# A change to a kernel

A Trainium2 kernel in raw Bass. Each change is traced through the code before it is run; then its result is given, and at the end why.

## The inputs

From the reference program:

~~~python
kernel_name = 'mk_decoder_postln_d1_seqx_r8_10b8e0'
~~~

The reference program's inputs, by name, type and shape:

~~~text
x: float32 [16, 128, 256]
ctx_512: float32 [16, 128, 64]
L0_attn_W_in: float32 [9248, 256]
L0_attn_conv_w: float32 [512, 1, 4]
L0_attn_conv_b: float32 [512]
L0_attn_A_log: float32 [32]
L0_attn_D_param: float32 [512]
L0_attn_dt_bias: float32 [32]
L0_attn_W_out: float32 [256, 512]
L0_ffn_gate: float32 [8, 256]
L0_ffn_expert_bias: float32 [8]
L0_ffn_w1: float32 [8, 128, 256]
L0_ffn_w2: float32 [8, 256, 128]
L0_ffn_w3: float32 [8, 128, 256]
L0_ffn_shared_w1: float32 [128, 256]
L0_ffn_shared_w2: float32 [256, 128]
L0_ffn_shared_w3: float32 [128, 256]
~~~

## The kernel

This version passes the check below. Parts that the changes do not touch are left out, as marked.

~~~python
from contextlib import ExitStack
import concourse.bass as bass
from concourse import mybir
ALU = mybir.AluOpType
ACT = mybir.ActivationFunctionType
AX = mybir.AxisListType
F32 = mybir.dt.float32
F32R = mybir.dt.float32r
F16 = mybir.dt.float16
BF16 = mybir.dt.bfloat16
P = 128
BATCH, L, DM, DCTX = 16, 128, 256, 64
KT = DM // P
H, HD, NST = 32, 16, 128
DI = H * HD
GROUPS = DI // P
SLOTS = H // GROUPS
TB = 4
TOK = BATCH // TB * L
NB = BATCH // TB
STEPS = GROUPS * TB
CHUNKS = 1 + SLOTS
NEVER = -1e30
EXPERTS = 8
EPS = 1e-5
W_SCALE = 16.0
def makers(nc, ctx):
    names = {}
    def sb(name, shape, dt):
        return ctx.enter_context(nc.sbuf_tensor(name, shape, dt))
    def ps(name, shape, dt=F32):
        return ctx.enter_context(nc.psum_tensor(name, shape, dt))
    def sem(name):
        if name not in names:
            names[name] = ctx.enter_context(nc.semaphore(name))
        return names[name]
    return sb, ps, sem
def build(nc, io):
    with ExitStack() as ctx:
        sb, ps, sem = makers(nc, ctx)
        acc = sb("acc", [P, BATCH, DM], F32)
        moments = [sb("mean_var1", [P, BATCH, 2], F32), sb("rstd1", [P, BATCH], F32), sb("expo1", [P, BATCH], F32)]
        heads = {"q_rows": sb("q_rows", [P, BATCH, 2, 4, L], F16), "k_rows": sb("k_rows", [P, BATCH, 2, 4, L], F16),
                 "q_parts": sb("q_parts", [P, 2, 8, 4, 32], F16), "ident": sb("ident", [P, P], F32), "ident16": sb("ident16", [P, P], F16)}
        mixer(nc, io, acc, moments, heads)
        w_up, w_gate, w_down = (sb(n, [P, EXPERTS * 2 * P], BF16) for n in ("w_up", "w_gate", "w_down"))
        small = {"ident": heads["ident"], "router": sb("router", [P, KT, 32], F32), "ebias": sb("ebias", [P, EXPERTS], F32),
                 "earlier": sb("earlier", [P, EXPERTS], F32), "s_up": sb("s_up", [P, 2, KT, P], F32), "s_down": sb("s_down", [P, DM], F32)}
# ... lines 49 to 55 left out
def mixer(nc, io, acc, moments, heads):
    with ExitStack() as ctx:
        sb, ps, sem = makers(nc, ctx)
        xt_hi = sb("xt_hi", [P, KT, TB, TOK], F16)
        xt_lo = sb("xt_lo", [P, KT, TB, TOK], F16)
        w_raw = sb("w_raw", [P, CHUNKS, KT, 2 * P], F32)
        w_hi = sb("w_hi", [P, CHUNKS, KT, 2 * P], F16)
        w_lo = sb("w_lo", [P, CHUNKS, KT, 2 * P], F16)
        wdt = sb("wdt", [P, KT, H], F32)
        wo_parts = sb("wo_parts", [P, 2, GROUPS, DM], F16)
        cw = sb("cw", [P, GROUPS, 5], F32)
        dskip = sb("dskip", [P, GROUPS], F32)
        dtb = sb("dtb", [P, 2], F32)
        q_rows, k_rows, q_parts, ident, ident16 = (heads[n] for n in ("q_rows", "k_rows", "q_parts", "ident", "ident16"))
        early = q_rows[:].rearrange("p b t g n -> p (b t g n)").bitcast(F32)
        dz = early[:, 0:4 * TOK].rearrange("p (i n) -> p i n", n=TOK)
        wo = early[:, 4 * TOK:6 * TOK].rearrange("p (g m) -> p g m", g=GROUPS)
        ones = early[:, 6 * TOK:7 * TOK]
        xt_raw = early[:, 8 * TOK:16 * TOK].rearrange("p (t k n) -> p t k n", t=TB, k=KT)
# ... lines 75 to 79 left out
        cum_t = sb("cum_t", [P, NB, TB * H], F32)
        conv_h = sb("conv_h", [P, NB, L], F32)
        th_gate = sb("th_gate", [P, TOK], F32)
        th_val = sb("th_val", [P, TOK], F32)
        gate2 = sb("gate2", [P, 2, TOK], F32)
        val_t = sb("val_t", [P, TOK], F32)
        val_pad = sb("val_pad", [P, 2, NB, 4, 2 * HD], F32)
        skip = sb("skip", [P, TOK], F32)
        y_parts = sb("y_parts", [P, 2, TOK], F16)
        rate = sb("rate", [P, 2], F32)
        late = w_raw[:].rearrange("p c k n -> p (c k n)")[0:2 * DCTX // 2, :]
        ctx_t = late[:, 0:BATCH * L].rearrange("p (i n) -> p i n", n=L)
# ... lines 92 to 110 stand in the diff
                eng.wait_ge(sem("conv_step"), 4 * m + 4)
            elif was == "gate":
                eng.wait_ge(sem("gate_silu"), m + 2)
            elif was[0] == "B":
# ... lines 115 to 124 stand in the diff
        cum_d = nc.dram_tensor("cum_scratch", (TB, NB * H, L), F32, kind="Internal").ap()
        def grp_prev(n):
            return ((n + STEPS - 1) // TB) % GROUPS
        def tb_prev(n):
            return (n + STEPS - 1) % TB
# ... lines 130 to 144 stand in the diff
            def load_rows(tb, quad, par):
                src = cum_d[bass.ds(tb, 1)].rearrange("t (b h) n -> (t b) h n", h=H)[:, bass.ds(4 * quad, 4), :]
                sp.dma_start(rows[:, par].rearrange("p b q n -> p b (q n)"),
                             src.rearrange("b q n -> b (q n)").partition_broadcast(P)).then_inc(sem(f"rows{par}"), 16)
# ... lines 149 to 160 stand in the diff
                sp.wait_ge(sem("mixed"), 8 * n + 4 * par + 1)
                load_rows(tb, grp * 2 + par, par)
            def load_keys(half, kvs):
                for kv in kvs:
                    for j, part in enumerate((0, 0, 1)):
                        r = 32 * j + 8 * kv
                        src = ctx_parts[32 * half + 8 * kv:32 * half + 8 * kv + 8, part]
                        sp.dma_start(k_rows[r:r + 8, 8 * half:8 * half + 8, :, kv, :].rearrange("d b t n -> d (b t) n"), src).then_inc(sem("k_load"), 16)
            with sp.Fori(0, GROUPS - 1) as g:
                next_rows(g * TB + 1, 0)
                next_rows(g * TB + 1, 1)
                for c in range(CHUNKS):
                    sp.wait_ge(sem("w_ready"), CHUNKS * g + c + 1)
                    sp.dma_start(w_raw[:, c].rearrange("p k n -> p (k n)"),
                                 io["w_in"][bass.ds(g + 1, 1), :, c].rearrange("g p k n -> (g p) (k n)")).then_inc(chunk_loaded(c), 16)
# ... lines 176 to 179 left out
            sp.wait_ge(sem("w_ready"), CHUNKS * GROUPS)
            sp.dma_start(ctx_t, io["ctx_t"]).then_inc(sem("in_ctx"), 16)
            sp.dma_start(ident16[:], io["ident16"]).then_inc(sem("in_ctx"), 16)
            next_rows(n + 1, 0)
            sp.wait_ge(sem("k_zero"), TB)
            for kv in range(4):
                sp.dma_start(k_rows[96 + 8 * kv:97 + 8 * kv, :, :, kv, :], io["ones16"]).then_inc(sem("k_load"), 16)
            next_rows(n + 1, 1)
            sp.wait_ge(sem("ctx_split"), 2)
# ... lines 189 to 196 left out
            sp.wait_ge(sem("k_load"), 16 * 28)
        @block.gpsimd
        def _(pool):
            def lo_part(g, c):
                pool.wait_ge(sem("w_hi"), CHUNKS * g + c + 1)
                nc.gpsimd.tensor_tensor(w_lo[:, c], w_raw[:, c], w_hi[:, c], ALU.subtract).then_inc(sem("w_ready"), 1)
            nc.gpsimd.memset(ones, 1.0).then_inc(sem("ones"), 1)
            nc.gpsimd.memset(val_pad[:], 0.0).then_inc(sem("zeroed"), 1)
            never = nc.gpsimd.to_reg(NEVER)
# ... lines 206 to 212 stand in the diff
                pool.wait_ge(sem(f"rows{par}"), 16 * n + 16)
                for q in range(4):
                    own = cum_t[:, :, bass.ds(tb * H + 4 * quad + q, 1)].broadcast_to([P, NB, L])
                    nc.gpsimd.tensor_tensor(rows[:, par, :, q], rows[:, par, :, q], own, ALU.subtract).then_inc(sem("since"), 1)
                    if q > 0:
                        causal(n, par, q - 1)
                    if q in chunks:
                        lo_part(0, chunks[q])
                causal(n, par, 3)
            def causal(n, par, q):
                pool.wait_ge(sem("since"), 8 * n + 4 * par + q + 1)
                pool.sem_inc(sem("apart_pool"), 1)
                nc.gpsimd.affine_select(rows[:, par, :, q], rows[:, par, :, q], [[0, NB], [1, L]], ALU.is_ge, never,
                                        base=0, channel_multiplier=-1).then_inc(sem("exponent"), 1)
            def inverse_root(t):
# ... lines 228 to 247 stand in the diff
                lo_part(g + 1, 1)
                exponents(n, 1)
                lo_part(g + 1, 2)
                lo_part(g + 1, 3)
# ... lines 252 to 260 stand in the diff
                    exponents(g * TB + t, 1)
                    exponents(g * TB + t + 1, 0)
                refill(g)
            pool.wait_ge(sem("in_x"), 32)
            def split_q(b):
# ... lines 266 to 268 left out
                split_query(nc, acc, q_parts, b, b % 2, 0).then_inc(sem("q_split"), 1)
                pool.wait_ge(sem("q_split"), 2 * b + 1)
                split_query(nc, acc, q_parts, b, b % 2, 1).then_inc(sem("q_split"), 1)
# ... lines 272 to 282 left out
            nc.gpsimd.tensor_tensor(ctx_parts[:, 1], ctx_t, ctx_parts[:, 0], ALU.subtract).then_inc(sem("ctx_split"), 1)
# ... lines 284 to 292 left out
            exponents(n + 3, 0)
            split_q(4)
            split_q(5)
            exponents(n + 3, 1)
            split_q(6)
            split_q(7)
            inverse_root(2)
            for b in range(8, BATCH - NB):
                split_q(b)
# ... lines 302 to 310 stand in the diff
            def hi_part(g, c, first=False):
                act.wait_ge(chunk_loaded(c), (16 * g + 16) * (1 if c < 3 else 2))
                if not first:
                    if c == 0:
# ... lines 315 to 324 stand in the diff
                nc.scalar.activation(dz[:, 2, s], dz[:, 1, s], ACT.Exp, scale=-1.0).then_inc(sem("dt_log"), 1)
                act.wait_ge(sem("dt_log"), done + 2)
# ... lines 327 to 336 stand in the diff
                act.wait_ge(sem("out_mm"), 2 * n + 1)
                nc.scalar.copy(y_parts[:, 0], skip[:]).then_inc(sem("y_hi"), 1)
            def decays(n, e):
                par = e // 4
                act.wait_ge(sem("exponent"), 8 * n + e + 1)
                nc.scalar.activation(rows[:, par, :, e % 4], rows[:, par, :, e % 4], ACT.Exp).then_inc(sem("decay_exp"), 1)
            def evac_b(n, s):
                act.wait_ge(sem("b_proj"), 8 * n + s + 1)
                act.wait_ge(sem("score_mm"), 8 * n + s + 1)
                nc.scalar.copy(bt[:, s % 2, 0], bank[f"B{s}"][:]).then_inc(sem("b_hi"), 1)
            def evac_c(n, s):
                act.wait_ge(sem("c_proj"), 8 * n + s + 1)
# ... lines 349 to 398 stand in the diff
                    hi_part(refill, 1)
                evac_c(n, 1)
                decays(n, 1)
                evac_b(n, 2)
                evac_c(n, 2)
                decays(n, 2)
                evac_b(n, 3)
                decays(n, 3)
                evac_c(n, 3)
                if refill is not None:
                    hi_part(refill, 2)
                    hi_part(refill, 3)
                for s in range(4, SLOTS):
                    evac_b(n, s)
                    if refill is not None:
                        hi_part(refill, s)
                    evac_c(n, s)
                    decays(n, s)
                    if s - 4 < len(queries):
                        evac_q(queries[s - 4])
                if refill is not None:
                    hi_part(refill, SLOTS)
# ... lines 421 to 439 left out
        def _(dve):
            dve.sem_inc(sem("gate_silu"), 1)
            dve.sem_inc(sem("val_silu"), 1)
            for name, n in (("b_evac", 1), ("c_evac", 2), ("mixed", 5), ("val_pad", 1), ("skip_add", 1), ("gated", 1), ("y_lo", 1), ("acc_add", 2)):
                dve.sem_inc(sem(name), n)
            def split_x(t):
                dve.wait_ge(sem("xt_hi"), t + 1)
                nc.vector.tensor_tensor(xt_lo[:, :, t, :], xt_raw[:, t], xt_hi[:, :, t, :], ALU.subtract).then_inc(sem("xt_lo"), 1)
            def sums(t):
                s = slice(t * L, t * L + L)
                nc.vector.tensor_tensor_scan(dz[:, 0, s], ones[:, s], dz[:, 3, s], 0.0, ALU.mult, ALU.add).then_inc(sem("dt_cum"), 1)
            def sums_turned(t0, t1):
                dve.wait_ge(sem("cum_turned"), t1)
# ... lines 453 to 460 stand in the diff
                dve.wait_ge(sem("dt_z"), 1 + 2 * (done > 0))
                nc.vector.tensor_scalar(dz[:, 0, s], dz[:, 0, s], 0.0, rate[:, 1:2], ALU.max, ALU.mult).then_inc(sem("dt_z"), 1)
            def rates(s, done):
                dve.wait_ge(sem("dt_log"), done + 3)
                dve.wait_ge(sem("dt_z"), 2 + 2 * (done > 0))
                nc.vector.scalar_tensor_tensor(out=dz[:, 3, s], in0=dz[:, 3, s], scalar=rate[:, 1:2], in1=dz[:, 0, s],
# ... lines 467 to 482 stand in the diff
                par = (s // 4) % 2
                dve.wait_ge(sem("score_mm"), m + 2)
                dve.wait_ge(sem("decay_exp"), 8 * n + s + 3)
                if s in (0, 4):
                    dve.wait_ge(sem("y_mm"), 2 * n + par + 1)
                nc.vector.tensor_tensor(mt[:, par, s % 4].rearrange("p (b n) -> p b n", b=NB), pscore[(s + 1) % 2][:].rearrange("p (b n) -> p b n", b=NB),
                                        rows[:, par, :, s % 4], ALU.mult).then_inc(sem("mixed"), 1)
            def add_skip(n):
                dve.wait_ge(sem("y_mm"), 2 * n + 2)
                nc.vector.scalar_tensor_tensor(out=skip[:], in0=val_t[:], scalar=dskip[:, bass.ds(grp_prev(n), 1)], in1=py[:],
                                               op0=ALU.mult, op1=ALU.add).then_inc(sem("skip_add"), 1)
            def gate_y(n):
                dve.wait_ge(sem("skip_add"), n + 1)
                nc.vector.scalar_tensor_tensor(out=skip[:], in0=skip[:], scalar=0.5 / W_SCALE ** 3, in1=gate2[:, bass.ds((n + 1) % 2, 1), :].rearrange("p o n -> p (o n)"),
                                               op0=ALU.mult, op1=ALU.mult).then_inc(sem("gated"), 1)
            def low_y(n):
                dve.wait_ge(sem("y_hi"), n + 1)
                nc.vector.tensor_tensor(y_parts[:, 1], skip[:], y_parts[:, 0], ALU.subtract).then_inc(sem("y_lo"), 1)
# ... lines 501 to 503 left out
                dve.wait_ge(sem("in_x"), 32)
                dve.wait_ge(sem("out_mm"), 2 * n + half + 2)
                nc.vector.tensor_tensor(a, bank[f"O{half}"][:].rearrange("p (b m) -> p b m", b=2), a, ALU.add).then_inc(sem("acc_add"), 1)
            def low_b(n, s):
                dve.wait_ge(sem("b_hi"), 8 * n + s + 1)
                nc.vector.tensor_tensor(bt[:, s % 2, 1], bank[f"B{s}"][:], bt[:, s % 2, 0], ALU.subtract).then_inc(sem("b_evac"), 1)
            def low_c(n, s):
                dve.wait_ge(sem("c_hi"), 8 * n + s + 1)
                nc.vector.tensor_tensor(ct[:, s % 2, 1], bank[f"C{s}"][:], ct[:, s % 2, 0], ALU.subtract).then_inc(sem("c_evac"), 1)
# ... lines 513 to 516 left out
            def convolve(n, k):
# ... lines 518 to 520 left out
                    dve.wait_ge(sem("val_proj"), n + 1)
                    nc.vector.tensor_scalar(conv_h[:], v, cw[:, bass.ds(g, 1), 3], cw[:, bass.ds(g, 1), 4], ALU.mult, ALU.add).then_inc(sem("conv_step"), 1)
                else:
                    dve.wait_ge(sem("conv_step"), 4 * n + k)
                    nc.vector.scalar_tensor_tensor(out=conv_h[:, :, k:], in0=v[:, :, :L - k], scalar=cw[:, bass.ds(g, 1), 3 - k],
                                                   in1=conv_h[:, :, k:], op0=ALU.mult, op1=ALU.add).then_inc(sem("conv_step"), 1)
            def gate_silu(n):
                dve.wait_ge(sem("gate_tanh"), n + 1)
                nc.vector.scalar_tensor_tensor(out=gate2[:, bass.ds(n % 2, 1), :].rearrange("p o n -> p (o n)"), in0=th_gate[:], scalar=1.0, in1=bank["gate"][:],
                                               op0=ALU.add, op1=ALU.mult).then_inc(sem("gate_silu"), 1)
            def val_silu(n):
                dve.wait_ge(sem("val_tanh"), n + 1)
                nc.vector.scalar_tensor_tensor(out=val_t[:], in0=th_val[:], scalar=1.0, in1=conv_h[:].rearrange("p b n -> p (b n)"),
                                               op0=ALU.add, op1=ALU.mult).then_inc(sem("val_silu"), 1)
            def pad_values(n):
                dve.wait_ge(sem("val_turned"), n + 1)
                t = bank["T"][:].rearrange("p (b q r d) -> p b q r d", b=NB, q=4, r=2)
                for par in range(2):
                    c = nc.vector.tensor_copy(val_pad[:, par, :, :, par * HD:par * HD + HD], t[:, :, :, par, :])
                c.then_inc(sem("val_pad"), 1)
            def first_step():
                for k in range(4):
                    convolve(0, k)
# ... lines 544 to 573 stand in the diff
                for k in range(1, 4):
                    convolve(n, k)
                gate_silu(n)
                low_b(n, 0)
                add_skip(n)
                low_c(n, 0)
                gate_y(n)
                low_b(n, 1)
                val_silu(n)
                low_c(n, 1)
                low_y(n)
                weigh(n, 0)
                low_b(n, 2)
                low_c(n, 2)
                weigh(n, 1)
                add_out(n, 0)
                add_out(n, 1)
                low_b(n, 3)
                low_c(n, 3)
                weigh(n, 2)
                pad_values(n)
                for s in range(4, SLOTS):
                    low_b(n, s)
                    low_c(n, s)
                    weigh(n, s - 1)
                    if norm:
                        for part in ((0, 1), (2,), (3,), (4,))[s - 4]:
                            norm_block(n, part)
# ... lines 602 to 613 left out
        def _(pe):
            for name, n in (("score_mm", 2), ("y_mm", 2), ("out_mm", 3), ("decay_exp", 2), ("y_hi", 1)):
                pe.sem_inc(sem(name), n)
            def project(n, name, c, half, done, split=None, count=0):
                consumed(pe, name, n)
                pe.wait_ge(sem("w_ready"), CHUNKS * (n // TB) + c + 1)
                if split is not None:
                    pe.wait_ge(sem(split), count)
                cols = slice(half * P, half * P + P)
                passes = [(w, x, k) for w, x in ((w_hi, xt_hi), (w_hi, xt_lo), (w_lo, xt_hi)) for k in range(KT)]
                for i, (w, x, k) in enumerate(passes):
                    mm = nc.tensor.matmul(bank[name][:], w[:, c, k, cols], x[:, k, bass.ds(n % TB, 1), :].rearrange("p o n -> p (o n)"),
                                          start=(i == 0), stop=(i == len(passes) - 1))
                mm.then_inc(sem(done), 1)
# ... lines 628 to 650 stand in the diff
            def scores(n, s):
                pe.wait_ge(sem("b_evac"), 8 * n + s + 2)
                pe.wait_ge(sem("c_evac"), 8 * n + s + 3)
                pe.wait_ge(sem("mixed"), 8 * n + s + 4)
                for b in range(NB):
                    cols = slice(b * L, b * L + L)
                    for i, (pb, pc) in enumerate(((0, 0), (0, 1), (1, 0))):
                        mm = nc.tensor.matmul(pscore[(s + 1) % 2][:, cols], bt[:, s % 2, pb, cols], ct[:, s % 2, pc, cols], start=(i == 0), stop=(i == 2))
                mm.then_inc(sem("score_mm"), 1)
            def outputs(n, par):
                pe.wait_ge(sem("mixed"), 8 * n + 4 * par + 9)
                if par == 0:
                    pe.wait_ge(sem("val_pad"), n + 2)
                    pe.wait_ge(sem("skip_add"), n + 1)
                for b in range(NB):
                    for q in range(4):
                        cols = slice(b * L, b * L + L)
                        mm = nc.tensor.matmul(py[32 * q:32 * q + 32, cols], val_pad[:, par, b, q, :], mt[:, par, q, cols],
                                              start=(par == 0 and b == 0), stop=(par == 1), skip_group_check=True)
                mm.then_inc(sem("y_mm"), 1)
            def out_project(n, last=False):
                pe.wait_ge(sem("wo_lo"), 1)
                pe.wait_ge(sem("y_lo"), n + 1)
                for half in range(2):
                    if not last:
                        consumed(pe, f"O{half}", n)
                    for b in range(2):
                        c = (2 * half + b) * L
                        for i, (py_, pw) in enumerate(((0, 0), (0, 1), (1, 0))):
# ... lines 680 to 687 stand in the diff
                mm.then_inc(sem("val_turned"), 1)
            def pair(n, s):
                project(n, f"B{s}", s + 1, 0, "b_proj")
# ... lines 691 to 720 stand in the diff
                scores(n, -1)
                project(n, "gate", 0, 1, "gate_proj")
                project(n, "B0", 1, 0, "b_proj")
                outputs(n - 1, 1)
                project(n, "C0", 1, 1, "c_proj")
                for s in range(1, SLOTS):
                    pair(n, s)
                    scores(n, s - 1)
# ... lines 729 to 741 stand in the diff
            step(STEPS - 2, range(0, 4))
            step(STEPS - 1, range(4, 8))
            scores(STEPS, -1)
            turn_q(8)
            outputs(STEPS - 1, 1)
            turn_q(9)
            out_project(STEPS, last=True)
            turn_q(10)
            turn_q(11)
def attention(nc, io, acc, moments, heads, small, w_up, w_gate, w_down):
    with ExitStack() as ctx:
        sb, ps, sem = makers(nc, ctx)
        ident = small["ident"]
        q_rows, k_rows, q_parts, ident16 = (heads[n] for n in ("q_rows", "k_rows", "q_parts", "ident16"))
        stats = sb("stats1", [P, NB, 6], F32)
        block_mv = sb("block_mv1", [P, NB, 2], F32)
        mean_var, rstd, expo = moments
        w_raw = sb("w_raw_e", [P, 3, EXPERTS * 2 * P], F32)
# ... lines 760 to 767 left out
        bank = [ps(f"bank_at{i}", [P, TOK]) for i in range(8)]
        pmax, ptr, pmx, pout, pturn = bank[0:2], bank[2:5], bank[5], bank[6], bank[7]
# ... lines 770 to 783 left out
                pe.wait_ge(sem("q_rows"), ring[j][1] + 1)
# ... lines 785 to 884 left out
        def _(dve):
            dve.sem_inc(sem("att"), 1)
            def evac_query(i):
                dve.wait_ge(sem("q_turn_mm"), i + 1)
                turned = ring_bank("query", i)[:].bitcast(F16).rearrange("p (i n) -> p i n", n=L)
                nc.vector.tensor_copy(q_rows[:, late + i].rearrange("p t g n -> p (t g) n"), turned).then_inc(sem("q_rows"), 1)
# ... lines 891 to 942 left out
        def _(pe):
# ... lines 944 to 952 left out
                    pe.wait_ge(sem("q_rows"), b - late + 1)
# ... lines 954 to 964 left out
            def times_values(b, slot, t):
# ... lines 966 to 968 left out
                for kv in range(4):
                    mm = nc.tensor.matmul(pout[32 * kv:32 * kv + 32, :], vals[:, slot, 4 * t + kv, :], probs[:, 4 * t + kv],
                                          start=True, stop=True, skip_group_check=True)
                mm.then_inc(sem("av_mm"), 1)
            def turn_out(b, t):
                pe.wait_ge(sem("out_evac"), 2 * b + t + 2)
                pe.wait_ge(sem("att"), 2 * b + t + 1)
                for g in range(4):
                    mm = nc.tensor.transpose(pturn[:, g * L:g * L + L], out_t[:, t, g * L:g * L + L], ident[:])
# ... lines 978 to 981 left out
            def turn_query(i):
                pe.wait_ge(sem("q_split"), 2 * i + 2)
                ring_free(pe, "query", i)
                turned = ring_bank("query", i)[:].bitcast(F16).rearrange("p (i n) -> p i n", n=L)
                for c in range(8):
                    mm = nc.tensor.transpose(turned[:, c, :], q_parts[:, i % 2, c].rearrange("p j c -> p (j c)"), ident16[:])
# ... lines 988 to 1052 left out
def experts(nc, io, acc, moments, small, w_up, w_gate, w_down):
    with ExitStack() as ctx:
        sb, ps, sem = makers(nc, ctx)
        mean_var, rstd, expo = moments
        ident, router, ebias, earlier, s_up, s_down = (small[n] for n in ("ident", "router", "ebias", "earlier", "s_up", "s_down"))
# ... lines 1058 to 1062 left out
        xt = sb("xt_ex", [P, KT, TB, TOK], F32)
# ... lines 1064 to 1078 left out
        bank = [ps(f"bank_ex{i}", [P, TOK]) for i in range(8)]
        pa, pb, pt, po = bank[0:2], bank[2:4], bank[4:6], bank[6:8]
        px = pt
        QUAD = EXPERTS // 2
# ... lines 1083 to 1089 left out
        def pair_free(eng, u):
            if turn(u) >= 2:
                was = users[turn(u) - 2]
# ... lines 1093 to 1111 left out
                pool.wait_ge(sem("xt"), KT * t + KT)
# ... lines 1113 to 1127 left out
                nc.scalar.copy(xt[:, i % KT, i // KT], px[i % 2][:]).then_inc(sem("xt"), 1)
# ... lines 1129 to 1262 left out
        def _(pe):
            def turn_x(t):
                for k in range(KT):
# ... lines 1266 to 1269 left out
                        pe.wait_ge(sem("xt"), i - 1)
                    for b in range(NB):
                        mm = nc.tensor.transpose(px[i % 2][:, b * L:b * L + L], acc[:, t * NB + b, k * P:k * P + P], ident[:])
                    mm.then_inc(sem("xt_mm"), 1)
            def shared_up(t, i):
                par = turn(f"S{t}") % 2
                pair_free(pe, f"S{t}")
                pe.wait_ge(sem("xt"), KT * t + KT)
                for k in range(KT):
                    mm = nc.tensor.matmul((pa, pb)[i][par][:], s_up[:, i, k, :], xt[:, k, t, :], start=(k == 0), stop=(k == KT - 1))
                mm.then_inc(sem(("up_mm", "gate_mm")[i]), 1)
            def expert_up(u):
# ... lines 1282 to 1285 left out
                for bank_, w, done in ((pa[par], w_up, "up_mm"), (pb[par], w_gate, "gate_mm")):
                    for k in range(KT):
                        c = (k * EXPERTS + half * QUAD) * P
                        mm = nc.tensor.matmul(bank_[:], xb[:, k, b // NB, b % NB * L:b % NB * L + L], w[:, c:c + TOK], start=(k == 0), stop=(k == KT - 1))
                    mm.then_inc(sem(done), 1)
            def turn_hidden(u):
# ... lines 1292 to 1294 left out
                for e in range(QUAD):
                    mm = nc.tensor.transpose(pt[u % 2][:].bitcast(BF16)[:, e * P:e * P + P], hid[:, u % 2, e * P:e * P + P], ident_b[:])
                mm.then_inc(sem("hid_turn"), 1)
            def down(u):
# ... lines 1299 to 1307 left out
                for e in range(QUAD):
                    c = (half * QUAD + e) * DM
                    mm = nc.tensor.matmul(out, hid_t[:, u % 2, e * P:e * P + P], w_down[:, c:c + DM], start=False, stop=(half == 1 and e == QUAD - 1))
# ... lines 1311 to 1315 left out
            pe.wait_ge(sem("xt"), TB * KT)
# ... lines 1317 to 1343 left out
def lay_out(inputs):
    import numpy as np
    order = np.arange(DM).reshape(KT, 4, 4, 8).transpose(0, 2, 1, 3).reshape(-1)
# ... lines 1347 to 1350 left out
        return np.take(a, order, axis=axis[n]) if n in axis else a
    x = f("x")
    W = f("L0_attn_W_in")
    xt = np.ascontiguousarray(x.reshape(TB, TOK, KT, P).transpose(3, 0, 2, 1))
    heads = [8 * g + 2 * q + par for g in range(GROUPS) for par in range(2) for q in range(4)]
    val, gate, Bp, Cp, dt = np.split(W, [DI, 2 * DI, 2 * DI + H * NST, 2 * DI + 2 * H * NST], axis=0)
# ... lines 1357 to 1359 left out
    w_in = np.ascontiguousarray(rows.reshape(GROUPS, CHUNKS, 2 * P, KT, P).transpose(0, 4, 1, 3, 2))
# ... lines 1361 to 1380 left out
        "earlier": np.tile(np.arange(EXPERTS, 0, -1, dtype=np.float32)[None], (P, 1)),
# ... lines 1382 to 1390 left out
        "dtb": np.ascontiguousarray(np.tile(np.stack([f("L0_attn_dt_bias")[heads], f("L0_attn_A_log")[heads]], 1), (TB, 1))),
# ... lines 1392 to 1397 left out
    arrays, io = {}, {}
    for name, a in lay_out(inputs).items():
        arrays["in_" + name] = a
        io[name] = nc.dram_tensor("in_" + name, a.shape, mybir.dt.from_np(a.dtype), kind="ExternalInput").ap()
# ... lines 1402 to 1405 left out
~~~

## The check

Each version is built for the chip and then run in the instruction-level simulator with its race detector on. The run must end, and the outputs must be finite and agree with the reference within bounds. A version can fail by a data race, a semaphore race, a deadlock, NaN or inf, wrong values, a read of memory that it has not written, or a refusal by the build. The simulator fills memory that was never written with NaN and refuses most reads of bytes that still belong to an earlier tile. The race detector takes semaphore waits and drains, with what follows from them, as order. Queue order serves between TensorE's matmuls and transposes, except in the row-tile case below; on another engine it does not order a compute instruction's write after an earlier compute instruction's read, whatever the distance. It also counts as data races, when nothing orders them, two engines on one PSUM bank and 32-partition quadrant, reads included; two matmuls from different row tiles of one tiling mode into one bank and quadrant; and two Pool instructions in which different Q7 cores both read or both write the same 16 partitions, the cores being counted from each operand's start partition. A wait on an engine's compute instruction covers its earlier compute instructions. Most reads of SBUF or PSUM bytes last written under another tensor's name are refused, padding included.

## Change 1, to the kernel above

~~~diff
--- before.py
+++ after.py
@@ -92,19 +92,21 @@
         ctx_parts = late[:, BATCH * L:2 * BATCH * L].bitcast(F16).rearrange("p (s i n) -> p s i n", s=2, n=L)
         stats = sb("stats0", [P, NB, 6], F32)
         block_mv = sb("block_mv0", [P, NB, 2], F32)
-        pring = [ps(f"pring{i}", [P, TOK]) for i in range(3)]
+        RING = 4
+        pring = [ps(f"pring{i}", [P, TOK]) for i in range(RING)]
         pscore = [ps(f"pscore{i}", [P, TOK]) for i in range(2)]
-        pcum = ps("pcum", [P, TB, NB, H])
+        pturn = ps("pturn", [P, TOK])
+        pcum = pturn[:].rearrange("p (t b h) -> p t b h", t=TB, b=NB)
         py = ps("py", [P, TOK])
-        pdt = ps("pdt", [P, TOK])
-        turned = [pcum[:].rearrange("p t b h -> p (t b h)").bitcast(F16).rearrange("p (i n) -> p i n", n=L),
-                  pdt[:].bitcast(F16).rearrange("p (i n) -> p i n", n=L)]
-        order = ["val", "gate", "B0", "C0", "B1", "C1", "B2", "C2", "O0", "O1", "B3", "C3", "T"]
+        pdt = py
+        turned = pturn[:].bitcast(F16).rearrange("p (i n) -> p i n", n=L)
+        order = ["val", "gate", "B0", "C0", "B1", "C1", "B2", "C2", "O0", "O1", "B3", "C3"]
         order += [f"{k}{s}" for s in range(4, SLOTS) for k in "BC"]
-        bank = {name: pring[i % 3] for i, name in enumerate(order)}
-        assert len(order) % 3 == 0
+        bank = {name: pring[i % RING] for i, name in enumerate(order)}
+        assert len(order) % RING == 0
+        bank["T"] = pturn
         def consumed(eng, name, n):
-            i = order.index(name) - 3
+            i = order.index(name) - RING
             m = n if i >= 0 else n - 1
             was = order[i % len(order)]
             if was == "val":
@@ -115,10 +117,8 @@
                 eng.wait_ge(sem("b_evac"), 8 * m + int(was[1]) + 2)
             elif was[0] == "C":
                 eng.wait_ge(sem("c_evac"), 8 * m + int(was[1]) + 3)
-            elif was[0] == "O":
+            else:
                 eng.wait_ge(sem("acc_add"), 2 * m + int(was[1]) + 1)
-            else:
-                eng.wait_ge(sem("val_pad"), m + 2)
         mean_var, rstd, expo = moments
         def chunk_loaded(c):
             return sem("in_w" + ("0", "1", "2", "34", "34", "56", "56", "78", "78")[c])
@@ -130,15 +130,16 @@
         block = ctx.enter_context(nc.Block())
         @block.sync
         def _(sp):
-            for t in range(TB):
-                sp.dma_start(xt_raw[:, t], io["xt"][:, t]).then_inc(sem(f"in_xt{t}"), 16)
             def load_chunk(c):
                 sp.dma_start(w_raw[:, c], io["w_in"][0, :, c]).then_inc(chunk_loaded(c), 16)
-            for t, name in ((cw, "cw"), (dskip, "dskip"), (ident, "ident")):
-                sp.dma_start(t[:], io[name]).then_inc(sem("in_early"), 16)
-            for c in range(2, CHUNKS):
+            def load_x(t):
+                sp.dma_start(xt_raw[:, t], io["xt"][:, t]).then_inc(sem(f"in_xt{t}"), 16)
+            load_x(0)
+            load_chunk(1)
+            load_chunk(2)
+            sp.dma_start(ident[:], io["ident"]).then_inc(sem("in_ident"), 16)
+            for c in range(3, CHUNKS):
                 load_chunk(c)
-            sp.dma_start(wo, io["wo"]).then_inc(sem("in_wo"), 16)
             def store_sums(t0, t1):
                 sp.dma_start(cum_d[t0:t1].rearrange("t p n -> p t n"),
                              dz[:, 0, t0 * L:t1 * L].rearrange("p (t n) -> p t n", n=L)).then_inc(sem("cum_out"), 16)
@@ -149,12 +150,18 @@
             sp.wait_ge(sem("dt_cum"), 1)
             store_sums(0, 1)
             sp.wait_ge(sem("cum_out"), 16)
-            for par in range(2):
-                load_rows(0, par, par)
+            load_rows(0, 0, 0)
+            for t in range(1, TB):
+                load_x(t)
+            sp.wait_ge(sem("rows0"), 16)
+            load_rows(0, 1, 1)
+            sp.dma_start(dskip[:], io["dskip"]).then_inc(sem("in_wo"), 16)
+            sp.dma_start(wo, io["wo"]).then_inc(sem("in_wo"), 16)
+            sp.wait_ge(sem("rows1"), 16)
+            sp.dma_start(acc[:], io["x"]).then_inc(sem("in_x"), 16)
+            sp.dma_start(expo[:], io["expo"]).then_inc(sem("in_x"), 16)
             sp.wait_ge(sem("dt_cum"), TB)
             store_sums(1, TB)
-            sp.dma_start(acc[:], io["x"]).then_inc(sem("in_x"), 16)
-            sp.dma_start(expo[:], io["expo"]).then_inc(sem("in_x"), 16)
             sp.wait_ge(sem("cum_out"), 32)
             def next_rows(n, par):
                 tb, grp = n % TB, n // TB
@@ -206,7 +213,7 @@
             def split_x(t):
                 pool.wait_ge(sem(f"in_xt{t}"), 16)
                 nc.gpsimd.tensor_copy(xt_hi[:, :, t, :], xt_raw[:, t]).then_inc(sem("xt_late"), 1)
-                pool.wait_ge(sem("xt_late"), 2 * t - 3)
+                pool.wait_ge(sem("xt_late"), 2 * t - 1)
                 nc.gpsimd.tensor_tensor(xt_lo[:, :, t, :], xt_raw[:, t], xt_hi[:, :, t, :], ALU.subtract).then_inc(sem("xt_late"), 1)
             def exponents(n, par, chunks={}):
                 tb, quad = n % TB, (n // TB) * 2 + par
@@ -228,20 +235,23 @@
                 pool.wait_ge(sem("ln_var"), t + 1)
                 r = rstd[:, t * NB:t * NB + NB]
                 nc.gpsimd.tensor_tensor(r, r, expo[:, 0:NB], ALU.pow).then_inc(sem("ln_rstd"), 1)
-            lo_part(0, 0)
-            lo_part(0, 1)
-            split_x(2)
-            split_x(3)
-            lo_part(0, 2)
-            lo_part(0, 3)
-            lo_part(0, 4)
+            pool.wait_ge(sem("w_ready"), 1)
+            for c in range(1, 5):
+                lo_part(0, c)
             pool.wait_ge(sem("cum_t"), 1)
             exponents(0, 0, {1: 5, 3: 6})
             exponents(0, 1, {1: 7, 3: 8})
-            pool.wait_ge(sem("cum_t"), 2)
+            split_x(1)
             pool.wait_ge(sem("wo_hi"), 1)
             nc.gpsimd.tensor_tensor(wo_parts[:, 1], wo, wo_parts[:, 0], ALU.subtract).then_inc(sem("wo_lo"), 1)
+            pool.wait_ge(sem("cum_t"), 2)
             exponents(1, 0)
+            exponents(1, 1)
+            split_x(2)
+            exponents(2, 0)
+            split_x(3)
+            exponents(2, 1)
+            exponents(3, 0)
             def refill(g):
                 n = g * TB + TB - 1
                 lo_part(g + 1, 0)
@@ -252,9 +262,6 @@
                 exponents(n + 1, 0)
                 for c in range(4, CHUNKS):
                     lo_part(g + 1, c)
-            with pool.Fori(1, TB - 1) as n:
-                exponents(n, 1)
-                exponents(n + 1, 0)
             refill(0)
             with pool.Fori(1, GROUPS - 1) as g:
                 with pool.Fori(0, TB - 1) as t:
@@ -302,9 +309,9 @@
         @block.scalar
         def _(act):
             act.dma_start(wdt[:], io["wdt"]).then_inc(sem("in_wdt"), 16)
+            act.dma_start(w_raw[:, 0], io["w_in"][0, :, 0]).then_inc(chunk_loaded(0), 16)
             act.dma_start(dtb[:], io["dtb"]).then_inc(sem("in_dtb"), 16)
-            for c in range(2):
-                act.dma_start(w_raw[:, c], io["w_in"][0, :, c]).then_inc(chunk_loaded(c), 16)
+            act.dma_start(cw[:], io["cw"]).then_inc(sem("in_dtb"), 16)
             def split_x(t):
                 act.wait_ge(sem(f"in_xt{t}"), 16)
                 nc.scalar.copy(xt_hi[:, :, t, :], xt_raw[:, t]).then_inc(sem("xt_hi"), 1)
@@ -315,10 +322,11 @@
                         act.wait_ge(sem("gate_proj"), TB * g)
                     else:
                         act.wait_ge(sem("c_proj"), (TB * g - 1) * SLOTS + c)
+                if first and c == 0:
+                    nc.scalar.mul(w_hi[:, c], w_raw[:, c], W_SCALE).then_inc(sem("w_hi"), 1)
+                    return
                 nc.scalar.mul(w_hi[:, c], w_raw[:, c], W_SCALE)
                 nc.scalar.mul(w_raw[:, c], w_raw[:, c], W_SCALE).then_inc(sem("w_hi"), 1)
-            act.wait_ge(sem("in_dtb"), 16)
-            nc.scalar.activation(rate[:, 0:1], dtb[:, 1:2], ACT.Exp).then_inc(sem("rate"), 1)
             def softplus(s, done):
                 nc.scalar.activation(dz[:, 1, s], (pdt if done else pscore[0])[:, s], ACT.Abs, bias=dtb[:, 0:1]).then_inc(sem("dt_log"), 1)
                 act.wait_ge(sem("dt_log"), done + 1)
@@ -327,10 +335,11 @@
                 nc.scalar.activation(dz[:, 3, s], dz[:, 2, s], ACT.Ln, bias=1.0).then_inc(sem("dt_log"), 1)
             split_x(0)
             hi_part(0, 0, True)
-            hi_part(0, 1, True)
+            act.wait_ge(sem("in_dtb"), 32)
+            nc.scalar.activation(rate[:, 0:1], dtb[:, 1:2], ACT.Exp).then_inc(sem("rate"), 1)
             act.wait_ge(sem("dt_mm"), 1)
             softplus(slice(0, L), 0)
-            split_x(1)
+            hi_part(0, 1, True)
             hi_part(0, 2, True)
             def high_y(n):
                 act.wait_ge(sem("gated"), n + 1)
@@ -349,50 +358,60 @@
                 nc.scalar.copy(ct[:, s % 2, 0], bank[f"C{s}"][:]).then_inc(sem("c_hi"), 1)
             def evac_q(b):
                 act.wait_ge(sem("q_turn_mm"), b + 1)
-                nc.scalar.copy(q_rows[:, b].rearrange("p t g n -> p (t g) n"), turned[b % 2]).then_inc(sem("q_rows"), 1)
-            def silus(n):
+                nc.scalar.copy(q_rows[:, b].rearrange("p t g n -> p (t g) n"), turned).then_inc(sem("q_rows"), 1)
+            def tanh_gate(n):
                 act.wait_ge(sem("gate_proj"), n + 1)
                 act.wait_ge(sem("gate_silu"), n + 1)
                 nc.scalar.activation(th_gate[:], bank["gate"][:], ACT.Tanh, scale=0.5 / W_SCALE).then_inc(sem("gate_tanh"), 1)
+            def tanh_val(n):
                 act.wait_ge(sem("conv_step"), 4 * n + 4)
                 act.wait_ge(sem("val_silu"), n + 1)
                 nc.scalar.activation(th_val[:], conv_h[:].rearrange("p b n -> p (b n)"), ACT.Tanh).then_inc(sem("val_tanh"), 1)
             def first_step():
-                silus(0)
+                tanh_gate(0)
+                evac_b(0, 0)
+                tanh_val(0)
+                hi_part(0, 3, True)
+                evac_c(0, 0)
+                hi_part(0, 4, True)
+                evac_b(0, 1)
+                evac_c(0, 1)
+                hi_part(0, 5, True)
+                evac_b(0, 2)
+                evac_c(0, 2)
+                decays(0, 0)
+                hi_part(0, 6, True)
+                evac_b(0, 3)
+                decays(0, 1)
+                evac_c(0, 3)
+                decays(0, 2)
+                hi_part(0, 7, True)
+                evac_b(0, 4)
+                decays(0, 3)
                 act.wait_ge(sem("dt_mm"), TB)
                 softplus(slice(L, TOK), 3)
-                for s in range(3):
-                    evac_b(0, s)
-                    evac_c(0, s)
-                    hi_part(0, s + 3, True)
-                evac_b(0, 3)
-                decays(0, 0)
-                evac_c(0, 3)
-                decays(0, 1)
-                hi_part(0, 6, True)
-                decays(0, 2)
-                evac_b(0, 4)
-                decays(0, 3)
                 evac_c(0, 4)
-                hi_part(0, 7, True)
+                hi_part(0, 8, True)
+                evac_b(0, 5)
                 decays(0, 4)
-                evac_b(0, 5)
                 evac_c(0, 5)
                 decays(0, 5)
-                hi_part(0, 8, True)
-                for s in range(6, SLOTS):
-                    evac_b(0, s)
-                    evac_c(0, s)
-                    decays(0, s)
-                act.wait_ge(sem("in_wo"), 16)
+                act.wait_ge(sem("in_wo"), 32)
                 nc.scalar.copy(wo_parts[:, 0], wo).then_inc(sem("wo_hi"), 1)
+                evac_b(0, 6)
+                evac_c(0, 6)
+                decays(0, 6)
+                evac_b(0, 7)
+                evac_c(0, 7)
+                decays(0, 7)
             def step(n, refill=None, queries=()):
-                silus(n)
-                if refill is not None:
-                    hi_part(refill, 0)
+                tanh_gate(n)
+                tanh_val(n)
                 evac_b(n, 0)
                 evac_c(n, 0)
                 decays(n, 0)
+                if refill is not None:
+                    hi_part(refill, 0)
                 evac_b(n, 1)
                 high_y(n)
                 if refill is not None:
@@ -453,8 +472,6 @@
                 for t in range(t0, t1):
                     c = nc.vector.tensor_copy(cum_t[:, :, t * H:t * H + H], pcum[:, t])
                 c.then_inc(sem("cum_t"), 1)
-            dve.wait_ge(sem("rate"), 1)
-            nc.vector.tensor_scalar(rate[:, 1:2], rate[:, 0:1], -1.0, None, ALU.mult).then_inc(sem("dt_rate"), 1)
             def step_sizes(s, done):
                 dve.wait_ge(sem("dt_log"), done + 1)
                 nc.vector.tensor_scalar(dz[:, 0, s], (pdt if done else pscore[0])[:, s], dtb[:, 0:1], None, ALU.add).then_inc(sem("dt_z"), 1)
@@ -467,16 +484,19 @@
                                                op0=ALU.mult, op1=ALU.add).then_inc(sem("dt_rate"), 1)
                 dve.wait_ge(sem("dt_rate"), 2 + (done > 0))
             split_x(0)
+            dve.wait_ge(sem("w_hi"), 1)
+            nc.vector.scalar_tensor_tensor(out=w_lo[:, 0], in0=w_raw[:, 0], scalar=W_SCALE, in1=w_hi[:, 0], op0=ALU.mult, op1=ALU.subtract).then_inc(sem("w_ready"), 1)
+            dve.wait_ge(sem("in_dtb"), 32)
+            nc.vector.tensor_scalar(cw[:, :, 0:4], cw[:, :, 0:4], 0.5 / W_SCALE, None, ALU.mult).then_inc(sem("cw_half"), 1)
+            nc.vector.tensor_scalar(cw[:, :, 4:5], cw[:, :, 4:5], 0.5, None, ALU.mult).then_inc(sem("cw_half"), 1)
+            dve.wait_ge(sem("rate"), 1)
+            nc.vector.tensor_scalar(rate[:, 1:2], rate[:, 0:1], -1.0, None, ALU.mult).then_inc(sem("dt_rate"), 1)
             dve.wait_ge(sem("dt_rate"), 1)
             step_sizes(slice(0, L), 0)
             dve.wait_ge(sem("ones"), 1)
             rates(slice(0, L), 0)
             sums(0)
-            dve.wait_ge(sem("in_early"), 48)
-            nc.vector.tensor_scalar(cw[:, :, 0:4], cw[:, :, 0:4], 0.5 / W_SCALE, None, ALU.mult).then_inc(sem("cw_half"), 1)
-            nc.vector.tensor_scalar(cw[:, :, 4:5], cw[:, :, 4:5], 0.5, None, ALU.mult).then_inc(sem("cw_half"), 1)
-            nc.vector.tensor_scalar(dskip[:], dskip[:], W_SCALE * W_SCALE, None, ALU.mult).then_inc(sem("cw_half"), 1)
-            dve.wait_ge(sem("cw_half"), 3)
+            dve.wait_ge(sem("cw_half"), 2)
             dve.wait_ge(sem("zeroed"), 1)
             def weigh(n, s):
                 m = 8 * n + s + 1
@@ -544,30 +564,37 @@
                 sums_turned(0, 1)
                 gate_silu(0)
                 low_b(0, 0)
-                split_x(1)
+                val_silu(0)
                 low_c(0, 0)
-                step_sizes(slice(L, TOK), 3)
-                low_b(0, 1)
-                val_silu(0)
-                low_c(0, 1)
-                rates(slice(L, TOK), 3)
-                low_b(0, 2)
-                sums(1)
-                low_c(0, 2)
-                sums(2)
+                for s in (1, 2):
+                    low_b(0, s)
+                    low_c(0, s)
                 weigh(0, 0)
                 low_b(0, 3)
                 weigh(0, 1)
                 low_c(0, 3)
-                sums(3)
                 weigh(0, 2)
                 pad_values(0)
-                for s in range(4, SLOTS):
-                    low_b(0, s)
-                    low_c(0, s)
-                    if s == 5:
-                        sums_turned(1, TB)
-                    weigh(0, s - 1)
+                low_b(0, 4)
+                weigh(0, 3)
+                step_sizes(slice(L, TOK), 3)
+                rates(slice(L, TOK), 3)
+                low_c(0, 4)
+                for t in range(1, TB):
+                    sums(t)
+                low_b(0, 5)
+                low_c(0, 5)
+                weigh(0, 4)
+                low_b(0, 6)
+                low_c(0, 6)
+                weigh(0, 5)
+                low_b(0, 7)
+                low_c(0, 7)
+                weigh(0, 6)
+                sums_turned(1, TB)
+                dve.wait_ge(sem("in_wo"), 32)
+                nc.vector.tensor_scalar(dskip[:], dskip[:], W_SCALE * W_SCALE, None, ALU.mult).then_inc(sem("cw_half"), 1)
+                dve.wait_ge(sem("cw_half"), 3)
             def step(n, norm=False):
                 convolve(n, 0)
                 weigh(n, -1)
@@ -628,23 +655,25 @@
             def warm(i):
                 nc.tensor.matmul(py[:], val_pad[:, 0].rearrange("p b q n -> p (b q n)")[:, 0:P], val_pad[:, 1].rearrange("p b q n -> p (b q n)"),
                                  start=True, stop=True)
-            pe.wait_ge(sem("zeroed"), 1)
-            warm(0)
-            warm(1)
-            pe.wait_ge(sem("in_wdt"), 16)
-            for t in range(TB):
+            def step_widths(t):
                 pe.wait_ge(sem(f"in_xt{t}"), 16)
                 for k in range(KT):
                     for b in range(NB):
                         mm = nc.tensor.matmul((pdt if t else pscore[0])[32 * b:32 * b + H, t * L:t * L + L], wdt[:, k, :], xt_raw[:, t, k, b * L:b * L + L],
                                               start=(k == 0), stop=(k == KT - 1), skip_group_check=True)
                 mm.then_inc(sem("dt_mm"), 1)
-                if t == 0:
-                    warm(2)
-                    project(0, "val", 0, 0, "val_proj", "xt_lo", 1)
+            pe.wait_ge(sem("zeroed"), 1)
+            warm(0)
+            pe.wait_ge(sem("in_wdt"), 16)
+            step_widths(0)
+            warm(1)
+            warm(2)
+            project(0, "val", 0, 0, "val_proj", "xt_lo", 1)
             def turn_sums(t0, t1):
                 if t0 == 0:
-                    pe.wait_ge(sem("in_early"), 48)
+                    pe.wait_ge(sem("in_ident"), 16)
+                else:
+                    pe.wait_ge(sem("val_pad"), 2)
                 for t in range(t0, t1):
                     pe.wait_ge(sem("dt_cum"), t + 1)
                     nc.tensor.transpose(pcum[:, t].rearrange("p b h -> p (b h)"), dz[:, 0, t * L:t * L + L], ident[:]).then_inc(sem("cum_turned"), 1)
@@ -680,8 +709,10 @@
                             mm = nc.tensor.matmul(bank[f"O{half}"][:, b * DM:b * DM + DM], y_parts[:, py_, c:c + L],
                                                   wo_parts[:, pw, bass.ds(grp_prev(n), 1), :].rearrange("p o m -> p (o m)"), start=(i == 0), stop=(i == 2))
                     mm.then_inc(sem("out_mm"), 1)
-            def turn_values(n):
-                consumed(pe, "T", n)
+            def turn_values(n, queries=0):
+                pe.wait_ge(sem("val_pad"), n + 1)
+                if queries:
+                    pe.wait_ge(sem("q_rows"), queries)
                 pe.wait_ge(sem("val_silu"), n + 2)
                 for b in range(NB):
                     mm = nc.tensor.transpose(bank["T"][:, b * L:b * L + L], val_t[:, b * L:b * L + L], ident[:])
@@ -691,30 +722,33 @@
                 project(n, f"C{s}", s + 1, 1, "c_proj")
             def first_step():
                 project(0, "gate", 0, 1, "gate_proj")
+                turn_sums(0, 1)
                 pair(0, 0)
-                turn_sums(0, 1)
                 pair(0, 1)
                 scores(0, 0)
                 pair(0, 2)
                 scores(0, 1)
+                for t in range(1, TB):
+                    step_widths(t)
                 pair(0, 3)
                 scores(0, 2)
                 turn_values(0)
                 for s in range(4, SLOTS):
                     pair(0, s)
                     scores(0, s - 1)
-                    if s == 4:
-                        turn_sums(1, TB)
                     if s == 5:
+                        pe.wait_ge(sem("dt_log"), 4)
+                        pe.wait_ge(sem("dt_z"), 3)
                         outputs(0, 0)
-                pe.wait_ge(sem("xt_lo"), 2)
-                pe.wait_ge(sem("xt_late"), 4)
+                turn_sums(1, TB)
+                pe.wait_ge(sem("xt_late"), 2)
             def turn_q(b):
                 pe.wait_ge(sem("q_split"), 2 * b + 2)
-                if b >= 2:
-                    pe.wait_ge(sem("q_rows"), b - 1)
+                pe.wait_ge(sem("val_pad"), min(STEPS - 2 + b // 4, STEPS - 1) + 2)
+                if b >= 1:
+                    pe.wait_ge(sem("q_rows"), b)
                 for i in range(8):
-                    mm = nc.tensor.transpose(turned[b % 2][:, i, :], q_parts[:, b % 2, i].rearrange("p j c -> p (j c)"), ident16[:])
+                    mm = nc.tensor.transpose(turned[:, i, :], q_parts[:, b % 2, i].rearrange("p j c -> p (j c)"), ident16[:])
                 mm.then_inc(sem("q_turn_mm"), 1)
             def step(n, queries=()):
                 project(n, "val", 0, 0, "val_proj")
@@ -729,13 +763,15 @@
                     if s == 2:
                         out_project(n)
                     if s == 3:
-                        turn_values(n)
+                        turn_values(n, queries[0] if queries else 0)
                     if s == 5:
                         outputs(n, 0)
                     if 4 <= s < 4 + len(queries):
                         turn_q(queries[s - 4])
             first_step()
-            with pe.Fori(1, STEPS - 2) as n:
+            step(1)
+            pe.wait_ge(sem("xt_late"), 6)
+            with pe.Fori(2, STEPS - 2) as n:
                 step(n)
             pe.wait_ge(sem("in_ctx"), 32)
             pe.wait_ge(sem("q_zero"), 1)
~~~

### Trace

**Step 1. Hunks in order.**
- Ring 3 to 4. `pcum`, `turned` and `T` share `pturn`, `pdt` becomes `py`, and `order` loses `T`.
- `consumed` loses its `val_pad` arm.
- SP: loads are reordered; `in_early` is split into `in_ident`, `in_dtb` and `in_wo`.
- Pool: `xt_late` counts, `split_x(1..3)` spread between `exponents`, loop unrolled.
- ACT: chunk 0 is not scaled in place; `rate` moves; `silus` is split; `first_step` and `step` are reordered.
- DVE: chunk 0's `w_lo`, the scaling of `cw` and `dskip`, and `first_step` order.
- PE: `step_widths` moves, with new waits in `turn_sums`, `turn_values`, `outputs(0,0)`, `turn_q`; `step(1)` peeled.

**Step 2. Ring arithmetic.** DI = 512, GROUPS = 4, SLOTS = 8, STEPS = 16. `order` has 12 + 8 = 20 names, and 20 % 4 = 0. PSUM is 4 + 2 + 1 + 1 = 8 banks of 2 KiB, which fits exactly.
Predecessors: val from B6, gate from C6, B0 from B7, C0 from C7, B1 from val, C1 from gate, B2 from B0, O0 from B1, O1 from C1, B3 from B2, B4 from O0, C4 from O1.
For n = 0, m = -1: B0 wants `b_evac` 1 and C0 wants `c_evac` 2. Both are preset.

**Step 3. Does B4 in step 0 overwrite B1 unguarded?** Step 0 has no out-projection, and the wait on `acc_add` 1 is met by the preset 2. Bank 0 last held B1. PE has already passed `scores(0, 1)`, which waited `b_evac` 3 and `c_evac` 4, so B1 and C1 are both drained. In a later step add_out(n,0) brings `acc_add` to 2n+1, exactly the count awaited. The final `out_project` skips `consumed`, but `scores(STEPS, -1)` waits `b_evac` 129, that is every slot.

**Step 4. Can `pdt = py` collide?** `warm` and `step_widths(1..3)` write it on PE, in queue order and with full-height K = 128. ACT's Abs reads it as `dt_log` increment 4. DVE's `step_sizes(.., 3)` waits `dt_log` 4, so the two reads are apart, and its add is `dt_z` increment 3. `outputs(0, 0)` waits `dt_log` 4 and `dt_z` 3 before writing. Its start matmuls then clear each quadrant's bits, which the Trainium skill's PSUM page says cover the bank by quadrant. Earlier t groups are complete when a later t's start clears bits. This bank closes.

**Step 5. `pturn`.** `turn_sums(0,1)` writes columns 0..127, and `sums_turned(0,1)` reads them. `turn_values(0)` has `val_pad` 1 (preset), but also `val_silu` 2, and `val_silu(0)` sits behind `sums_turned(0,1)` on DVE. `turn_sums(1,TB)` waits `val_pad` 2, so T of step 0 is copied out. `sums_turned(1,TB)` waits `cum_turned` 4. `turn_values(1)` waits `val_silu` 3, later on DVE than that read. The middle steps use `val_pad` n+1.
At step 14, `turn_q(0)` waits `val_pad` 14+2 = 16, which is pad_values(14). `turn_q(b)` waits `q_rows` b. At step 15 `turn_values(15, 4)` waits `q_rows` 4, so queries 0..3 are evacuated; `turn_q(4)` then waits `val_pad` 17. ACT, DVE and PE never meet in the bank.

**Step 6. Does the single query bank deadlock?** In step 14, `turn_q(1)` at s = 5 needs `evac_q(0)`, placed on ACT after `decays(14, 4)`. Those exponents precede `split_q(4)` on Pool. `split_q(4)` and `(5)` need at most `turn_q(3)`, at s = 7, which needs `evac_q(2)` at s = 6. `exponents(n + 3, 1)` then follows. At the tail, `turn_q(9)` needs `evac_q(8)`. The ACT tail is left out. Should `high_y(STEPS)` precede it there, it depends on `outputs(STEPS - 1, 1)`, already issued before `turn_q(9)`.

**Step 7. Chunk 0.** ACT writes w_hi = 16·raw and returns. DVE waits `w_hi` 1 and forms 16·raw − w_hi. Pool waits `w_ready` 1 before its own increments, so the two incrementers are ordered. The refill waits `w_ready` 1, after both reads. `w_raw[:, 0]` stays unscaled, and no printed reader follows. The operands are SBUF with the element types the other splits use.

**Step 8. DMA counts.** `in_dtb` carries dtb and cw, and both engines wait 32. `in_wo` carries dskip and wo, waits 32. `in_ident` is 16 before the first transpose. `cw_half` 2 precedes `convolve`, and 3 is awaited after dskip. `xt_raw[:, t]` keeps one semaphore per t. Any `in_early` user in left-out lines cannot be seen.

**Step 9. First step by hand, for deadlock.** PE runs val, gate, `turn_sums(0,1)` (dt_cum 1, DVE before convolve), then B0, C0. B1 waits `conv_step` 4. C1 waits `gate_silu` 2, DVE after `sums_turned(0,1)`, whose transpose is already issued. ACT reaches `tanh_val(0)` after `evac_b(0,0)`, which needs chunk 1 only, split before.
Pool's `lo_part(0,6)` waits `w_hi` 7. ACT's `hi_part(0,6)` follows `decays(0,0)`, whose causal is issued earlier. `lo_part(0,7)` waits hi 7, behind `decays(0,2)`, also issued earlier. hi 8 follows `evac_c(0,4)`, which needs chunk 5.
DVE `weigh(0,3)` needs `scores(0,3)`, with `c_evac` 6 from low_c(0,3), and `decays(0,3)`, which precedes softplus on ACT. `low_c(0,4)` follows `rates`, and rates waits `dt_log` 6, before `evac_c(0,4)`. `scores(0,4)` then goes on. There is no cycle.

**Step 10. xt on Pool.** `split_x(1)` waits 2·1−1 = 1, t = 2 waits 3 and t = 3 waits 5. PE waits 2 before step 1 and 6 before step 2. Between them, `exponents(1,1)` needs `mixed` 13, that is weigh(1,−1), inside step 1. `exponents(2,0)` needs 17, that is weigh(1,3), also in step 1. `exponents(2,1)` needs 21, step 2, and comes after `split_x(3)`. The peel is therefore sufficient and does not lock.

**Step 11. ACT steps and refill.** `hi_part(refill, 0)` now follows `decays(n, 0)`. Pool issued `exponents(n,0)` before `refill` (for g = 0, `exponents(3, 0)` is the line just above). `evac_c` has no score wait, but every `evac_b(s)` precedes its `evac_c(s)`, so the slot wait holds.

**Step 12. Reuse of `q_rows` bytes and cum scratch.** dz, wo and xt_raw readers all end before step 14: `cum_out` 32 gates later rows, and PE's transposes precede ACT's query copies. `cum_t` writes for t ≥ 1 touch other columns than `exponents(0,*)` reads.

**Step 13. Forecast.** No fault was met. The riskiest new access is `outputs(0, 0)` into `py` after two engines read `pdt`, closed by `pe.wait_ge(sem("dt_z"), 3)` together with `dt_log` 4. Residual doubt lies in unseen lines. A pass is expected.

Verdict before the run: it passes the check (chance of passing: 84 in 100).

### Result

The version passed the check. It also gave the right result on a Trainium2 chip.

## Why change 1 passed

A near version failed with a data race:

~~~text
PsumBankConflict: PSUM bank conflict (core 0): PE WRITE(py) and the earlier Activation READ(py) both use PSUM bank 7, partitions 0-31, and nothing orders them: the earlier instruction is Activation instruction #41 and engine PE is only synchronized with Activation instructions through #40.
Prior Instruction I-1088 : ACT Activation wait:S[dt_mm]>=4 out=[dt.float32@q_rows_set+640:[[8192, 128], [1, 384]]] in=[dt.float32@py_set+128:[[512, 128], [1, 384]], dt.float32@dtb_set:[[2, 128], [1, 1]], 1, 0] func=ActivationFunctionType.Abs  update:S[dt_log]++1
[cut]
~~~

From that version to this one (the hunks that bear on the fault; 5 others are left out):

~~~diff
--- before.py
+++ after.py
@@ -395,17 +389,17 @@
                 evac_b(0, 4)
                 decays(0, 3)
-                evac_c(0, 4)
                 act.wait_ge(sem("dt_mm"), TB)
                 softplus(slice(L, TOK), 3)
+                evac_c(0, 4)
+                hi_part(0, 8, True)
                 evac_b(0, 5)
-                hi_part(0, 8, True)
+                decays(0, 4)
                 evac_c(0, 5)
-                decays(0, 4)
+                decays(0, 5)
+                act.wait_ge(sem("in_wo"), 32)
+                nc.scalar.copy(wo_parts[:, 0], wo).then_inc(sem("wo_hi"), 1)
                 evac_b(0, 6)
-                decays(0, 5)
                 evac_c(0, 6)
                 decays(0, 6)
-                act.wait_ge(sem("in_wo"), 32)
-                nc.scalar.copy(wo_parts[:, 0], wo).then_inc(sem("wo_hi"), 1)
                 evac_b(0, 7)
                 evac_c(0, 7)
@@ -586,12 +577,11 @@
                 pad_values(0)
                 low_b(0, 4)
-                low_c(0, 4)
                 weigh(0, 3)
                 step_sizes(slice(L, TOK), 3)
+                rates(slice(L, TOK), 3)
+                low_c(0, 4)
+                for t in range(1, TB):
+                    sums(t)
                 low_b(0, 5)
-                rates(slice(L, TOK), 3)
-                sums(1)
-                sums(2)
-                sums(3)
                 low_c(0, 5)
                 weigh(0, 4)
@@ -737,13 +729,15 @@
                 pair(0, 2)
                 scores(0, 1)
+                for t in range(1, TB):
+                    step_widths(t)
                 pair(0, 3)
                 scores(0, 2)
                 turn_values(0)
-                for t in range(1, TB):
-                    step_widths(t)
                 for s in range(4, SLOTS):
                     pair(0, s)
                     scores(0, s - 1)
                     if s == 5:
+                        pe.wait_ge(sem("dt_log"), 4)
+                        pe.wait_ge(sem("dt_z"), 3)
                         outputs(0, 0)
                 turn_sums(1, TB)
~~~

The riskiest reuse is `pdt = py`. In step 0 the late step widths go into `py`. ACT (`Abs`) and DVE (`step_sizes`) read them there, and then PE's `outputs(0, 0)` overwrites the bank.

The near version's message names Activation #41, which waits `S[dt_mm]>=4` and reads `py`, against a PE write to bank 7. PE knew Activation only through #40. That write is likely `outputs(0, 0)`. In that version `evac_c(0, 4)` stood just before the softplus, and `low_c(0, 4)` before `step_sizes`. So `scores(0, 4)`, waiting `c_evac` 7, covered neither read.

This version adds `pe.wait_ge(sem("dt_log"), 4)` and `pe.wait_ge(sem("dt_z"), 3)`. The first softplus gives `dt_log` 1 to 3, so its 4th increment is the late `Abs`. The 3rd `dt_z` is the late add. The moved lines order the same accesses again: `low_c(0, 4)` now follows `rates`, which waits `dt_log` 6, and `scores(0, 4)` precedes `outputs(0, 0)`. Which of the two alone would suffice was not run.

The deciding rule, no two engines on one bank and quadrant unordered, is in the message and on the skill's PSUM page. The earlier kernel gave `pdt` a bank of its own.

The trace in hindsight. Step 4 decided it: it named the two readers of `pdt` and closed them with `dt_log` 4 and `dt_z` 3, and these counts recount correctly. It did not mention the second order through `c_evac` 7 and `low_c(0, 4)`.

Step 6 rests partly on left-out lines, namely the waits in `split_q` and the ACT tail. Step 8 leaves other users of `in_early` open. The pass settles these doubts for the simulator, and the separate chip run gave the right result.

To carry over. When a scratch PSUM bank is merged with an accumulator's bank, list every engine that reads the scratch values and check that the accumulator's first matmul waits, directly or through a chain, on each of those reads.
